# A change to a kernel

A Trainium2 kernel in raw Bass. Each change is traced through the code before it is run; then its result is given, and at the end why.

## The inputs

The reference program's inputs, by name, type and shape:

~~~text
x: float32 [32, 512, 512]
ctx_1024: float32 [32, 512, 512]
L0_xattn_q_norm_g: float32 [512]
L0_xattn_q_norm_b: float32 [512]
L0_xattn_kv_norm_g: float32 [512]
L0_xattn_kv_norm_b: float32 [512]
L0_xattn_Wq: float32 [512, 512]
L0_xattn_Wk: float32 [512, 512]
L0_xattn_Wv: float32 [512, 512]
L0_xattn_Wo: float32 [512, 512]
L0_xattn_bo: float32 [512]
~~~

## The kernel

This version passes the check below. Parts that the changes do not touch are left out, as marked.

~~~python
from contextlib import ExitStack
import concourse.bass as bass
from concourse import mybir
ALU = mybir.AluOpType
ACT = mybir.ActivationFunctionType
AX_X = mybir.AxisListType.X
AX_XY = mybir.AxisListType.XY
F32 = mybir.dt.float32
F32R = mybir.dt.float32r
P = 128
D = 512
NC = D // P
HEADS = 16
DH = D // HEADS
NZ = D // DH
HU = P // DH
NU = HEADS // HU
KROWS = 3 * DH
SROW = KROWS
SHIFTS = P - SROW
SCALE = float(DH) ** -0.5
EPS = 1e-5
PARTS = 3
OVER_BATCH = ("v", "o", "gelu", "res_add", "store", "res", "load", "ln", "la", "lv", "norm", "x", "first_res", "ob")
ORDER = {
    "pe": (
        "q*3 z st*2 v s st s st v s st*2 s v st s st s v s st*2 s v st s*2 st v st s st s st s st s pv s*2 pv m "
        "k*3 o*2",
        "st*2 o st*2 q st q*2 k st k st*2 k st x st s*2 pv s st*2 z st s x s st x st s st s x*2 pv s x s x s*2 x "
        "o*2 s*2 o s o s o s o m o*3",
        "k st s*2 k s st s st s st k st s st s z st s*2 st*2 s st s st s st s st s st*2 s*2 st pv*2 m q*3",
        "k st*2 k st*2 k st q st*2 q st q st*2 pv st*2 z st s*2 st*2 s st s*2 pv s*2 v s*2 v s*2 v s*2 v s*2 v s "
        "v m",
    ),
    "act": (
        "q st*10 norm v st*6 v split mh mx*3 k mx",
        "norm st*4 gelu st*2 q st*2 x st norm k st norm st norm st*2 x st x st*2 x norm x norm*2 x*3 gelu*2 mh "
        "mx*4 split",
        "gelu st*5 k st*11 mh split mx*4 q",
        "st*6 k st*6 q st*4 v*2 mh split mx*4",
    ),
    "dve": (
        "q zt s*2 ln s*2 zr la ln lv s*2 zb s*3 la lv s*4 cn ln s*2 la s md ln lv ln ml la*2 k ob",
        "lv ln lv ln la*2 q s x s k lv s ln zt s*2 x*2 lv zr s la lv x s x s*2 x*2 s zb s x s*2 ob s*3 ob md cn "
        "ml ob",
        "s*7 k s*7 zt s*2 zr zb cn md ml q",
        "k zt s*3 zr q s*2 zb s*11 md cn ml",
    ),
    "pool": (
        "ln*2 add split add ln add*2 res_add add*2",
        "ln*2 add*2 ln*3 add res_add add res_add add*2 split",
        "add*6 split",
        "add res_add add*5 split",
    ),
    "sp": (
        "load*8 rq rk store",
        "res rq rk store",
        "rk store rq",
        "first_res res store rq rk first_res",
    ),
}
def items(engine):
    orders = [order.split() for order in ORDER[engine]]
    early = sum(int(t.partition("*")[2] or 1) for t in orders[NU - 1] if t.partition("*")[0] == "v")
    steps, of_batch = [], {"v": early}
    for s, order in enumerate(orders):
        of_step, step = {}, []
        if s == NU - 1:
            of_batch["v"] = 0
        for token in order:
            kind, _, times = token.partition("*")
            for _i in range(int(times or 1)):
                count = of_batch if kind in OVER_BATCH else of_step
                i = count.get(kind, 0)
                count[kind] = i + 1
                if kind in ("st", "s"):
                    step.append((kind, i // NC, i % NC))
                elif engine == "pe" and kind in ("q", "k", "v", "o"):
                    step.append((kind, i // PARTS, i % PARTS))
                else:
                    step.append((kind, i, 0))
        steps.append(step)
    return steps
def first_of(plan, engine, s):
    return next(kind for kind, n, part in plan[engine][s] if kind in ("q", "k"))
PLAN = {engine: items(engine) for engine in ORDER}
for _n in range(2 * NC):
    _s = next(_i for _i in range(NU) if ("x", _n, 0) in PLAN["pe"][_i])
    _at = PLAN["pe"][_s].index(("x", _n, 0))
    assert _s > 1 or _s == 1 and _at > PLAN["pe"][1].index(("q" if _n < NC else "k", 0, PARTS - 1))
    for _i in range(_s, NU - 1):
        for _j, (_kind, _v, _part) in enumerate(PLAN["pe"][_i]):
            assert _n < NC or _kind != "v" or _i == _s and _j < _at
AFTER_ST = []
for _s in range(NU):
    _last = PLAN["pe"][_s].index(("st", NC - 1, HU - 1))
    AFTER_ST.append(next(_n for _kind, _n, _part in PLAN["pe"][_s][_last:] if _kind == "pv"))
GEN = []
GEN_AT = {}
for _s in range(NU):
    for _kind, _n, _part in PLAN["pe"][_s]:
# ... lines 102 to 105 left out
            _off = _s + {"q": 2, "k": 2, "m": 1, "z": -1}[_kind]
            GEN_AT[(_kind, _off % NU)] = len(GEN)
            GEN.append((_kind, _off // NU, _off % NU, NU))
assert len(GEN) % 2 == 0
def build(nc, x, ctx_in, q_g, q_b, kv_g, kv_b, wq, wk, wv, wo, bo, out):
    B = x.shape[0]
    with ExitStack() as es:
        def sb(name, shape, dt=F32):
            return es.enter_context(nc.sbuf_tensor(name, shape, dt))
        def ps(name):
            return es.enter_context(nc.psum_tensor(name, [P, D], F32))
        def sem(name):
            return es.enter_context(nc.semaphore(name))
        w_hl = {n: sb(f"w_{n}", [P, 2, NC, D], F32R) for n in "qkvo"}
        q_stack = sb("q_stack", [P, 2, HU, D], F32R)
        k_stack = sb("k_stack", [P, 2, HU, D], F32R)
        q_nat = sb("q_nat", [P, 2, D], F32R)
        k_nat = sb("k_nat", [P, 2, D], F32R)
        xt = {"x": sb("xT", [P, 2, NC, D], F32R), "c": sb("cT", [P, 2, NC, D], F32R)}
        v_sb = sb("v_sb", [P, NC, D])
        probs = sb("probs", [P, NC, HU, D])
        ctx_hl = sb("ctx_hl", [P, 2, NU, D], F32R)
        ctx_n = sb("ctx_n", [P, D])
        tok = sb("tok", [P, 2 * NC, D])
        res = sb("res", [P, 2, D])
        act_out = sb("act_out", [P, D])
        bias_all = sb("bias_all", [P, D])
        z_inv = sb("z_inv", [P, NZ])
        ident = sb("ident", [P, P])
        ones = sb("ones", [P, P])
        maxes = sb("maxes", [P, 2, P])
# ... lines 137 to 152 left out
        bias_v = sb("bias_v", [P, NU])
        norm_rows = sb("norm_rows", [4 * NC, P])
        norm_cols = sb("norm_cols", [P, 4, NC])
        score = [ps(f"score{i}") for i in range(NC)]
        ctx_ps = [ps(f"ctx{i}") for i in range(2)]
        gen = [ps(f"gen{i}") for i in range(2)]
        full = {k: sem(f"{k}_in_psum") for k in "vomzxqk"}
        free = {k: sem(f"{k}_out_of_psum") for k in "vomzxqk"}
        st_full = sem("st_full")
        s_full = sem("s_full")
        exp_done = sem("exp_done")
        max_done = sem("max_done")
        pv_done = sem("pv_done")
        q_hi = sem("q_hi")
# ... lines 167 to 172 left out
        stack_used = sem("stack_used")
        q_stacked = sem("q_stacked")
        k_stacked = sem("k_stacked")
        pool_added = sem("pool_added")
        ctx_read = sem("ctx_read")
# ... lines 178 to 192 left out
        w_loaded = {n: sem(f"w_{n}_loaded") for n in "qkvo"}
        cols_loaded = sem("cols_loaded")
        bias_mm = sem("bias_mm")
        bias_row = sem("bias_row")
        bias_turned = sem("bias_turned")
        bias_cols = sem("bias_cols")
        w_scaled = sem("w_scaled")
        bo_loaded = sem("bo_loaded")
        bo_mm = sem("bo_mm")
        bo_ready = sem("bo_ready")
# ... lines 203 to 210 left out
        def known(b):
            return isinstance(b, int)
        def raw(ap):
            return ap.bitcast(F32)
        def valid(b):
            return not known(b) or 0 <= b < B
        def wait(eng, s, value):
            assert known(value) or value.min_val > 0
            if not known(value) or value > 0:
                eng.wait_ge(s, value)
        def last(b):
            return known(b) and b == B - 1
        def score_of_o(n):
            return score[(n + 2) % NC]
        def o_bank(b, n):
            return score_of_o(n) if last(b) else gen_at("o", n)
        def unit(b, s, off):
            return b + (s + off) // NU, (s + off) % NU
        def gen_at(kind, n):
            return gen[GEN_AT[(kind, n)] % 2]
        def gen_bank(eng, b, kind, n):
            back = GEN_AT[(kind, n)] - 2
            while back > -3 * len(GEN):
                kind2, off, n2, per = GEN[back % len(GEN)]
                b2 = b + off + back // len(GEN)
                if valid(b2):
                    wait(eng, free[kind2], b2 * per + n2 + 1)
                    break
                back -= 2
            return gen_at(kind, n)
        def by_head(name, ap):
            return ap.rearrange("p (u j d) -> p u j d", j=HU, d=DH) if name in "qk" else ap
        def scaled(name, c):
            return v_sb[:, c, :] if name == "q" else tok[:, c, :]
        def by_dim(name, ap):
            return ap.rearrange("p (u d j) -> p u j d", j=HU, d=DH) if name in "qk" else ap
        def all_batches(eng, batch):
            batch(-1)
            batch(0)
            with eng.Fori(1, B - 1) as b:
                batch(b)
            batch(B - 1)
            batch(B)
        block = es.enter_context(nc.Block())
        @block.sync
        def _(sp):
            def prepare(b, s):
                if (b, s) == (-1, 1):
                    for n, (name, w) in enumerate((("q", wq), ("k", wk), ("v", wv), ("o", wo))):
                        sp.dma_start(probs[:, n], w.rearrange("(c p) n -> p c n", p=P)).then_inc(w_loaded[name], 16)
            def load_tile(b, i):
                if valid(b - 1):
                    wait(sp, full["x"], 8 * (b - 1) + i + 1)
                src = x_v[NC * b + i] if i < NC else c_v[NC * b + i - NC]
                sp.dma_start(tok[:, i, :], src).then_inc(tile_loaded[i], 16)
            def load_residual(b, i):
                if last(b):
                    wait(sp, full["x"], 8 * (B - 1) + i + 1)
                    sp.dma_start(tok[:, i, :], x_v[NC * b + i]).then_inc(tile_loaded[i], 16)
                    return
                wait(sp, stored[i % 2], 16 * (2 * b + i // 2))
                sp.dma_start(res[:, i % 2, :], x_v[NC * b + i]).then_inc(res_loaded[i % 2], 16)
            def restack(u, nat, stack, parts, done):
                for third, part in enumerate(parts):
                    sp.dma_start(raw(stack[DH * third:DH * (third + 1), u % 2, :, :]),
                                 raw(nat[:, part, :])).then_inc(done, 16)
            def batch(b):
                for s in range(NU):
                    if known(b):
                        prepare(b, s)
                    b1, u1 = unit(b, s, 1)
                    b2, u2 = unit(b, s, 2)
                    for kind, n, part in PLAN["sp"][s]:
                        if kind == "load" and valid(b + 1):
                            load_tile(b + 1, n)
                        if kind in ("rq", "rk") and valid(b2):
                            which = kind[1]
                            wait(sp, free[which], NU * b2 + u2 + 1)
                            wait(sp, stack_used, NU * b2 + u2 + 1)
                            if which == "q":
                                restack(u2, q_nat, q_stack, (0, 0, 1), q_stacked)
                            else:
                                restack(u2, k_nat, k_stack, (0, 1, 0), k_stacked)
                        if kind == "res" and valid(b - 1) and not last(b - 1):
                            load_residual(b - 1, 2 + n)
                        if kind == "first_res" and valid(b):
                            load_residual(b, n)
                            if last(b):
                                load_residual(b, n + 2)
                        if kind == "store" and valid(b - 1):
                            wait(sp, act_out_free, 4 * (b - 1) + n + 2)
                            src = tok[:, n, :] if last(b - 1) else res[:, n % 2, :]
                            sp.dma_start(out_v[NC * (b - 1) + n], src).then_inc(stored[n % 2], 16)
# ... lines 304 to 307 left out
        def _(pool):
# ... lines 309 to 321 left out
            pool.affine_select(out=low_row[:], in_=low_row[:], compare_op=ALU.is_ge, fill=1.0,
                               base=SROW + SHIFTS // 2 - 1, pattern=[[0, 1]], channel_multiplier=-1).then_inc(consts, 1)
            def prepare(b, s):
                if (b, s) == (-1, 2):
                    pool.wait_ge(cols_ready, 1)
                    for n, (name, gain) in enumerate((("q", 0), ("k", 2))):
                        pool.wait_ge(w_loaded[name], 16)
                        pool.wait_ge(full["x"], NC)
                        for c in range(NC):
                            pool.tensor_scalar(by_dim(name, scaled(name, c)), by_head(name, probs[:, n, c, :]),
                                               norm_cols[:, gain, c:c + 1], None, ALU.mult).then_inc(w_scaled, 1)
            def add(t, n):
                c, half = n // 2, n % 2
                heads = slice(HU // 2 * half, HU // 2 * (half + 1))
                wait(pool, exp_done, 16 * t + HU * (c + 1) + 2 * (half + 1))
                wait(pool, pv_done, 4 * t + c + 2)
                if c > 0:
                    wait(pool, pool_added, 6 * t + n - 1)
                pool.tensor_tensor(probs[:, c + 1, heads], probs[:, c + 1, heads], probs[:, c, heads],
                                   ALU.add).then_inc(pool_added, 1)
            def batch(b):
                for s in range(NU):
                    if known(b):
                        prepare(b, s)
                    bp, up = unit(b, s, -1)
                    for kind, n, part in PLAN["pool"][s]:
                        if kind == "add" and valid(b) and not (last(b) and s == NU - 1):
                            add(NU * b + s, n)
                        if kind == "ln" and valid(b + 1):
                            k = 8 * (b + 1) + n
                            wait(pool, ln_var, k + 1)
                            wait(pool, ln_done, k - 7)
                            pool.tensor_tensor(rstd[:, n:n + 1], var_eps[:, n:n + 1], minus_half[:],
                                               ALU.pow).then_inc(ln_rstd, 1)
                            wait(pool, ln_rstd, k + 1)
                            pool.tensor_tensor(neg_shift[:, n:n + 1], neg_mean[:, n:n + 1], rstd[:, n:n + 1],
                                               ALU.mult).then_inc(ln_shift, 1)
                        if kind == "res_add" and valid(b - 1) and not last(b - 1):
                            wait(pool, free["o"], 4 * (b - 1) + n + 1)
                            wait(pool, res_loaded[n % 2], 16 * (2 * (b - 1) + n // 2 + 1))
                            pool.tensor_tensor(res[:, n % 2], res[:, n % 2], act_out[:], ALU.add).then_inc(act_out_free, 1)
                        if kind == "split" and valid(bp):
                            wait(pool, ctx_hi, NU * bp + up + 1)
                            pool.tensor_tensor(ctx_hl[:, 1, up], ctx_n[:], raw(ctx_hl[:, 0, up]),
                                               ALU.subtract).then_inc(ctx_split, 1)
            all_batches(pool, batch)
        @block.scalar
        def _(act):
# ... lines 370 to 373 left out
            def high_weights(n, name, gain):
                act.wait_ge(w_loaded[name], 16)
                for c in range(NC):
                    if name in "qk":
                        act.wait_ge(w_scaled, NC * n + c + 1)
                        act.activation(w_hl[name][:, 0, c, :], scaled(name, c), ACT.Identity).then_inc(w_hi, 1)
                    else:
                        act.activation(w_hl[name][:, 0, c, :], probs[:, n, c, :], ACT.Identity,
                                       scale=1.0 if gain is None else norm_cols[:, gain, c:c + 1]).then_inc(w_hi, 1)
            def prepare(b, s):
                if (b, s) == (-1, 2):
                    act.wait_ge(cols_ready, 1)
                    high_weights(0, "q", 0)
                    high_weights(1, "k", 2)
                    act.wait_ge(bias_cols, 1)
                    act.wait_ge(mask_made, 2)
                if (b, s) == (-1, 3):
                    high_weights(2, "v", 2)
                    high_weights(3, "o", None)
            def batch(b):
                for s in range(NU):
# ... lines 395 to 398 left out
                    for kind, n, part in PLAN["act"][s]:
                        if kind in ("q", "k") and known(b) and kind == first_of(PLAN, "act", s):
                            prepare(b, s)
                        if kind == "st" and valid(b):
                            if n < 3 and part % 2 == 0:
                                wait(act, pool_added, 6 * (t - 1) + 2 * n + part // 2 + 1)
                            if n == 3 and part == 0:
                                wait(act, full["z"], t)
                            i = HU * n + part
                            wait(act, st_full, 16 * t + i + 1)
                            act.activation(probs[:, n, part, :], score[i % 2][:], ACT.Exp,
                                           scale=SCALE).then_inc(exp_done, 1)
                        if kind == "split" and valid(bp):
                            wait(act, ctx_read, NU * bp + up + 1)
                            if up == 0:
                                wait(act, full["o"], NC * b)
# ... lines 415 to 436 left out
                        if kind == "q" and valid(b2):
                            wait(act, full["q"], NU * b2 + u2 + 1)
                            wait(act, q_stacked, 48 * (NU * b2 + u2))
                            act.activation(q_nat[:, 0, :], gen_at("q", u2)[:], ACT.Identity,
                                           bias=bias_q[:, u2:u2 + 1]).then_inc(q_hi, 1)
                        if kind == "k" and valid(b2):
                            wait(act, full["k"], NU * b2 + u2 + 1)
                            wait(act, k_stacked, 48 * (NU * b2 + u2))
                            act.activation(k_nat[:, 0, :], gen_at("k", u2)[:], ACT.Identity,
                                           bias=bias_k[:, u2:u2 + 1]).then_inc(k_hi, 1)
                        if kind == "mh" and valid(b1):
                            wait(act, full["m"], NU * b1 + u1 + 1)
# ... lines 449 to 458 left out
        def _(dve):
# ... lines 460 to 468 left out
            def low_weights(n, name, gain):
                for c in range(NC):
                    dve.wait_ge(w_hi, NC * n + c + 1)
                    dst, high = w_hl[name][:, 1, c, :], raw(w_hl[name][:, 0, c, :])
                    if name in "qk":
                        dve.tensor_tensor(dst, scaled(name, c), high, ALU.subtract).then_inc(w_ready, 1)
                    elif gain is None:
                        dve.tensor_tensor(dst, probs[:, n, c, :], high, ALU.subtract).then_inc(w_ready, 1)
                    else:
                        dve.scalar_tensor_tensor(out=dst, in0=probs[:, n, c, :], scalar=norm_cols[:, gain, c:c + 1], in1=high,
                                                 op0=ALU.mult, op1=ALU.subtract).then_inc(w_ready, 1)
            def turned_row(n, name):
                dve.wait_ge(bias_mm, n + 1)
                for u in range(NU):
                    cols = slice(P * u, P * (u + 1))
                    mm = dve.tensor_copy(res[0:1, n, cols].rearrange("p (d j) -> p j d", j=HU),
                                         score[n][0:1, cols].rearrange("p (j d) -> p j d", d=DH))
                mm.then_inc(bias_row, 1)
            def prepare(b, s):
                if (b, s) == (-1, 2):
                    low_weights(0, "q", 0)
                    turned_row(0, "q")
                    turned_row(1, "k")
                    low_weights(1, "k", 2)
                    dve.wait_ge(bias_turned, 1)
                    dve.tensor_copy(bias_q[:], score[2][:, 0:NU])
                    dve.tensor_copy(bias_k[:], score[2][:, NU:2 * NU]).then_inc(bias_cols, 1)
                    dve.wait_ge(bias_mm, 3)
                    dve.tensor_copy(bias_v[:], ctx_ps[1][:, 0:NU]).then_inc(bias_cols, 1)
                    dve.wait_ge(bias_cols, 2)
                    dve.wait_ge(mask_made, 2)
                    for slot in range(2):
                        dve.tensor_copy(k_stack[SROW:P, slot, :, :],
                                        head_mask[SROW:P, :].unsqueeze(2).to_broadcast([SHIFTS, HU, D])).then_inc(mask_made, 1)
                if (b, s) == (-1, 3):
                    low_weights(2, "v", 2)
                if (b, s) == (0, 0):
                    dve.wait_ge(bo_mm, 1)
                    dve.tensor_copy(bias_all[:], ctx_ps[0][:]).then_inc(bo_ready, 1)
                    low_weights(3, "o", None)
                    dve.wait_ge(bo_ready, 1)
            def low_part(dst, psum, hi, done, bias=None):
                if bias is None:
                    dve.tensor_tensor(dst, psum, raw(hi), ALU.subtract).then_inc(done, 1)
                else:
                    dve.scalar_tensor_tensor(out=dst, in0=psum, scalar=bias, in1=raw(hi), op0=ALU.add,
                                             op1=ALU.subtract).then_inc(done, 1)
            def batch(b):
                for s in range(NU):
# ... lines 518 to 521 left out
                    for kind, n, part in PLAN["dve"][s]:
                        if kind in ("q", "k") and known(b) and kind == first_of(PLAN, "dve", s):
                            prepare(b, s)
                        if kind == "s" and valid(b1):
                            i = NC * n + part
                            if i == 0:
                                wait(dve, full["m"], t1 - 1)
                            wait(dve, s_full, 16 * t1 + i + 1)
                            dve.tensor_reduce(maxes[:, u1 % 2, SROW + i:SROW + i + 1], score[2 + i % 2][:], AX_X, ALU.max,
                                              negate=True).then_inc(max_done, 1)
                        if kind == "zt" and valid(bp):
                            wait(dve, full["z"], tp + 1)
                            wait(dve, ctx_split, tp)
                            dve.transpose(ctx_n[:], gen_at("z", up)[:]).then_inc(free["z"], 1)
# ... lines 536 to 542 left out
                        if kind == "cn" and valid(bp):
                            wait(dve, z_spread, tp + 1)
                            wait(dve, pv_done, 4 * tp + 4)
                            dve.tensor_tensor(ctx_n[:], ctx_ps[up % 2][:], ctx_n[:], ALU.mult).then_inc(ctx_read, 1)
                        if kind == "ln" and valid(b + 1):
                            wait(dve, tile_loaded[n], 16 * (b + 2))
                            dve.bn_stats(stats[:, n, :], tok[:, n, :]).then_inc(ln_stats, 1)
# ... lines 550 to 599 left out
        def _(pe):
# ... lines 601 to 604 left out
            def bias_row_chunk(n, name, shift, c):
                if c == 0:
                    pe.wait_ge(w_loaded[name], 16)
                mm = pe.matmul(score[n][0:1, :], norm_cols[:, shift, c:c + 1], probs[:, n, c, :], start=(c == 0),
                               stop=(c == NC - 1))
                if c == NC - 1:
                    mm.then_inc(bias_mm, 1)
            def prepare(kind, b, s):
                if (kind, b, s) == ("q", -1, 2):
                    for c in range(NC):
                        bias_row_chunk(1, "k", 3, c)
                    pe.wait_ge(w_loaded["v"], 16)
                    for u in range(NU):
                        for c in range(NC):
                            mm = pe.matmul(ctx_ps[1][:, u:u + 1], probs[:, 2, c, P * u:P * (u + 1)],
                                           norm_cols[:, 3, c:c + 1], start=(c == 0), stop=(c == NC - 1))
                    mm.then_inc(bias_mm, 1)
                    pe.wait_ge(bias_row, 2)
                    for n in range(2):
                        for u in range(NU):
                            mm = pe.matmul(score[2][:, NU * n + u:NU * n + u + 1], res[0:1, n, P * u:P * (u + 1)],
                                           ones[0:1, 0:1], start=True, stop=True)
                    mm.then_inc(bias_turned, 1)
                    pe.wait_ge(w_ready, 8)
                if (kind, b, s) == ("q", -1, 3):
                    pe.wait_ge(bias_cols, 2)
                    pe.wait_ge(w_loaded["o"], 16)
                    pe.wait_ge(bo_loaded, 16)
                    for u in range(NU):
                        pe.matmul(ctx_ps[0][:, :], bias_v[:, u:u + 1].to_broadcast([P, P]), probs[:, 3, u, :],
                                  start=(u == 0), stop=False)
                    pe.matmul(ctx_ps[0][:, :], ones[0:1, :], bias_all[0:1, :], start=False, stop=True).then_inc(bo_mm, 1)
                if kind == "v" and b + s // (NU - 1) == 0:
                    pe.wait_ge(w_ready, 12)
                if (kind, b, s) == ("st", 0, 0):
                    pe.wait_ge(mask_made, 4)
                    pe.wait_ge(bo_ready, 1)
                    pe.wait_ge(w_ready, 16)
            def last_products(tiles, chunks):
                for n in tiles:
                    for part, (hs, hm) in enumerate(((0, 0), (0, 1), (1, 0))):
                        for c in chunks:
                            mm = pe.matmul(score_of_o(n)[:, :], ctx_hl[:, hs, c, P * n:P * (n + 1)],
                                           w_hl["o"][:, hm, c, :], start=(part == 0 and c == 0),
                                           stop=(part == PARTS - 1 and c == NC - 1))
                    if NC - 1 in chunks:
                        mm.then_inc(full["o"], 1)
            def product(bank, stationary, moving, part):
                hs, hm = ((0, 0), (0, 1), (1, 0))[part]
                for c in range(NC):
                    mm = pe.matmul(bank[:, :], stationary(hs, c), moving(hm, c), start=(part == 0 and c == 0),
                                   stop=(part == PARTS - 1 and c == NC - 1))
                return mm
            def batch(b):
                for s in range(NU):
# ... lines 660 to 663 left out
                    for kind, n, part in PLAN["pe"][s]:
# ... lines 665 to 668 left out
                        if kind == "st" and valid(b):
                            i = HU * n + part
                            if i == 0:
                                wait(pe, shift_rows, NC * (t + 1))
                            wait(pe, exp_done, 16 * t + i - 1)
                            pe.matmul(score[i % 2][:, :], k_stack[:, s % 2, part, P * n:P * (n + 1)],
                                      q_stack[:, s % 2, part, :], start=True, stop=True).then_inc(st_full, 1)
                        if kind == "s" and valid(b1):
                            i = NC * n + part
                            if i == 0:
                                wait(pe, q_stacked, 48 * (t1 + 1))
                                wait(pe, k_stacked, 48 * (t1 + 1))
                            wait(pe, max_done, 16 * t1 + i - 1)
                            pe.matmul(score[2 + i % 2][:, :], q_stack[0:KROWS, u1 % 2, n, P * part:P * (part + 1)],
                                      k_stack[0:KROWS, u1 % 2, n, :], start=True, stop=True).then_inc(s_full, 1)
                        if (kind, n) == ("pv", 1) and last(b) and s == NU - 1:
                            wait(pe, max_done, 16 * NU * B)
                            wait(pe, ctx_split, NU * B - 2)
                            last_products((0, 1), (0, 1))
                        if kind == "pv" and valid(b):
                            wait(pe, exp_done, 16 * t + 8 * n + 8)
                            if n == 0:
                                wait(pe, ctx_read, t - 1)
                            if s == 0:
                                wait(pe, free["v"], 4 * b + 2 * n + 2)
                            for c in (2 * n, 2 * n + 1):
                                for j in range(HU):
                                    lo = P * s + DH * j
                                    mm = pe.matmul(ctx_ps[s % 2][DH * j:DH * (j + 1), :], v_sb[:, c, lo:lo + DH],
                                                   probs[:, c, j, :], start=(c == 0), stop=(c == NC - 1))
                                    if n == AFTER_ST[s] and c % 2 == 0 and j == 0:
                                        mm.then_inc(stack_used, 1)
                                mm.then_inc(pv_done, 1)
                        if kind == "z" and valid(bp):
# ... lines 703 to 766 left out
_INS = ["x", "ctx_1024", "L0_xattn_q_norm_g", "L0_xattn_q_norm_b", "L0_xattn_kv_norm_g", "L0_xattn_kv_norm_b",
        "L0_xattn_Wq", "L0_xattn_Wk", "L0_xattn_Wv", "L0_xattn_Wo", "L0_xattn_bo"]
def kernel(**inputs):
# ... lines 770 to 774 left out
    for name in _INS:
        a = np.ascontiguousarray(inputs[name])
        arrays[f"in_{name}"] = a
        args.append(nc.dram_tensor(f"in_{name}", a.shape, mybir.dt.from_np(a.dtype), kind="ExternalInput").ap())
    shape = arrays["in_x"].shape
    args.append(nc.dram_tensor("out_0", shape, F32, kind="ExternalOutput").ap())
# ... lines 781 to 784 left out
~~~

## The check

Each version is built for the chip and then run in the instruction-level simulator with its race detector on. The run must end, and the outputs must be finite and agree with the reference within bounds. A version can fail by a data race, a semaphore race, a deadlock, NaN or inf, wrong values, a read of memory that it has not written, or a refusal by the build. The simulator fills memory that was never written with NaN and refuses most reads of bytes that still belong to an earlier tile.

## Change 1, to the kernel above

~~~diff
--- before.py
+++ after.py
@@ -21,6 +21,8 @@
 SCALE = float(DH) ** -0.5
 EPS = 1e-5
 PARTS = 3
+NGEN = 3
+NSCORE = 4
 OVER_BATCH = ("v", "o", "gelu", "res_add", "store", "res", "load", "ln", "la", "lv", "norm", "x", "first_res", "ob")
 ORDER = {
     "pe": (
@@ -95,6 +97,9 @@
 for _s in range(NU):
     _last = PLAN["pe"][_s].index(("st", NC - 1, HU - 1))
     AFTER_ST.append(next(_n for _kind, _n, _part in PLAN["pe"][_s][_last:] if _kind == "pv"))
+SCORES = [[(_kind, HU * _n + _part) for _kind, _n, _part in PLAN["pe"][_s] if _kind in ("st", "s")] for _s in range(NU)]
+SCORE_AT = {(_s, *_item): _i for _s in range(NU) for _i, _item in enumerate(SCORES[_s])}
+PER_STEP = 2 * NC * HU
 GEN = []
 GEN_AT = {}
 for _s in range(NU):
@@ -106,7 +111,9 @@
             _off = _s + {"q": 2, "k": 2, "m": 1, "z": -1}[_kind]
             GEN_AT[(_kind, _off % NU)] = len(GEN)
             GEN.append((_kind, _off // NU, _off % NU, NU))
-assert len(GEN) % 2 == 0
+def bank_before(i, count, banks):
+    batch, at = divmod(i, count)
+    return i - banks if at >= banks else batch * count - 1 - (count - 1 - at) % banks
 def build(nc, x, ctx_in, q_g, q_b, kv_g, kv_b, wq, wk, wv, wo, bo, out):
     B = x.shape[0]
     with ExitStack() as es:
@@ -153,9 +160,9 @@
         bias_v = sb("bias_v", [P, NU])
         norm_rows = sb("norm_rows", [4 * NC, P])
         norm_cols = sb("norm_cols", [P, 4, NC])
-        score = [ps(f"score{i}") for i in range(NC)]
-        ctx_ps = [ps(f"ctx{i}") for i in range(2)]
-        gen = [ps(f"gen{i}") for i in range(2)]
+        score = [ps(f"score{i}") for i in range(NSCORE)]
+        ctx_ps = ps("ctx")
+        gen = [ps(f"gen{i}") for i in range(NGEN)]
         full = {k: sem(f"{k}_in_psum") for k in "vomzxqk"}
         free = {k: sem(f"{k}_out_of_psum") for k in "vomzxqk"}
         st_full = sem("st_full")
@@ -220,24 +227,39 @@
                 eng.wait_ge(s, value)
         def last(b):
             return known(b) and b == B - 1
-        def score_of_o(n):
-            return score[(n + 2) % NC]
+        def last_bank(n):
+            if n < 2:
+                return gen[(GEN_AT[("z", NU - 1)] + 1 + n) % NGEN]
+            return score[n]
         def o_bank(b, n):
-            return score_of_o(n) if last(b) else gen_at("o", n)
+            return last_bank(n) if last(b) else gen_at("o", n)
         def unit(b, s, off):
             return b + (s + off) // NU, (s + off) % NU
         def gen_at(kind, n):
-            return gen[GEN_AT[(kind, n)] % 2]
+            return gen[GEN_AT[(kind, n)] % NGEN]
         def gen_bank(eng, b, kind, n):
-            back = GEN_AT[(kind, n)] - 2
+            back = bank_before(GEN_AT[(kind, n)], len(GEN), NGEN)
             while back > -3 * len(GEN):
                 kind2, off, n2, per = GEN[back % len(GEN)]
                 b2 = b + off + back // len(GEN)
                 if valid(b2):
                     wait(eng, free[kind2], b2 * per + n2 + 1)
                     break
-                back -= 2
+                back = bank_before(back, len(GEN), NGEN)
             return gen_at(kind, n)
+        def score_at(s, kind, i):
+            return score[(PER_STEP * s + SCORE_AT[(s, kind, i)]) % NSCORE]
+        def score_bank(eng, b, s, kind, i):
+            back = bank_before(PER_STEP * s + SCORE_AT[(s, kind, i)], PER_STEP * NU, NSCORE)
+            while back > -2 * PER_STEP * NU:
+                b2, s2 = b + back // (PER_STEP * NU), back % (PER_STEP * NU) // PER_STEP
+                kind2, i2 = SCORES[s2][back % PER_STEP]
+                b3, u3 = unit(b2, s2, 0 if kind2 == "st" else 1)
+                if valid(b3):
+                    wait(eng, exp_done if kind2 == "st" else max_done, 16 * (NU * b3 + u3) + i2 + 1)
+                    break
+                back = bank_before(back, PER_STEP * NU, NSCORE)
+            return score_at(s, kind, i)
         def by_head(name, ap):
             return ap.rearrange("p (u j d) -> p u j d", j=HU, d=DH) if name in "qk" else ap
         def scaled(name, c):
@@ -406,7 +428,7 @@
                                 wait(act, full["z"], t)
                             i = HU * n + part
                             wait(act, st_full, 16 * t + i + 1)
-                            act.activation(probs[:, n, part, :], score[i % 2][:], ACT.Exp,
+                            act.activation(probs[:, n, part, :], score_at(s, "st", i)[:], ACT.Exp,
                                            scale=SCALE).then_inc(exp_done, 1)
                         if kind == "split" and valid(bp):
                             wait(act, ctx_read, NU * bp + up + 1)
@@ -494,7 +516,7 @@
                     dve.tensor_copy(bias_q[:], score[2][:, 0:NU])
                     dve.tensor_copy(bias_k[:], score[2][:, NU:2 * NU]).then_inc(bias_cols, 1)
                     dve.wait_ge(bias_mm, 3)
-                    dve.tensor_copy(bias_v[:], ctx_ps[1][:, 0:NU]).then_inc(bias_cols, 1)
+                    dve.tensor_copy(bias_v[:], score[3][:, 0:NU]).then_inc(bias_cols, 1)
                     dve.wait_ge(bias_cols, 2)
                     dve.wait_ge(mask_made, 2)
                     for slot in range(2):
@@ -504,7 +526,7 @@
                     low_weights(2, "v", 2)
                 if (b, s) == (0, 0):
                     dve.wait_ge(bo_mm, 1)
-                    dve.tensor_copy(bias_all[:], ctx_ps[0][:]).then_inc(bo_ready, 1)
+                    dve.tensor_copy(bias_all[:], ctx_ps[:]).then_inc(bo_ready, 1)
                     low_weights(3, "o", None)
                     dve.wait_ge(bo_ready, 1)
             def low_part(dst, psum, hi, done, bias=None):
@@ -527,7 +549,7 @@
                             if i == 0:
                                 wait(dve, full["m"], t1 - 1)
                             wait(dve, s_full, 16 * t1 + i + 1)
-                            dve.tensor_reduce(maxes[:, u1 % 2, SROW + i:SROW + i + 1], score[2 + i % 2][:], AX_X, ALU.max,
+                            dve.tensor_reduce(maxes[:, u1 % 2, SROW + i:SROW + i + 1], score_at(s, "s", i)[:], AX_X, ALU.max,
                                               negate=True).then_inc(max_done, 1)
                         if kind == "zt" and valid(bp):
                             wait(dve, full["z"], tp + 1)
@@ -543,7 +565,7 @@
                         if kind == "cn" and valid(bp):
                             wait(dve, z_spread, tp + 1)
                             wait(dve, pv_done, 4 * tp + 4)
-                            dve.tensor_tensor(ctx_n[:], ctx_ps[up % 2][:], ctx_n[:], ALU.mult).then_inc(ctx_read, 1)
+                            dve.tensor_tensor(ctx_n[:], ctx_ps[:], ctx_n[:], ALU.mult).then_inc(ctx_read, 1)
                         if kind == "ln" and valid(b + 1):
                             wait(dve, tile_loaded[n], 16 * (b + 2))
                             dve.bn_stats(stats[:, n, :], tok[:, n, :]).then_inc(ln_stats, 1)
@@ -616,7 +638,7 @@
                     pe.wait_ge(w_loaded["v"], 16)
                     for u in range(NU):
                         for c in range(NC):
-                            mm = pe.matmul(ctx_ps[1][:, u:u + 1], probs[:, 2, c, P * u:P * (u + 1)],
+                            mm = pe.matmul(score[3][:, u:u + 1], probs[:, 2, c, P * u:P * (u + 1)],
                                            norm_cols[:, 3, c:c + 1], start=(c == 0), stop=(c == NC - 1))
                     mm.then_inc(bias_mm, 1)
                     pe.wait_ge(bias_row, 2)
@@ -631,9 +653,9 @@
                     pe.wait_ge(w_loaded["o"], 16)
                     pe.wait_ge(bo_loaded, 16)
                     for u in range(NU):
-                        pe.matmul(ctx_ps[0][:, :], bias_v[:, u:u + 1].to_broadcast([P, P]), probs[:, 3, u, :],
+                        pe.matmul(ctx_ps[:, :], bias_v[:, u:u + 1].to_broadcast([P, P]), probs[:, 3, u, :],
                                   start=(u == 0), stop=False)
-                    pe.matmul(ctx_ps[0][:, :], ones[0:1, :], bias_all[0:1, :], start=False, stop=True).then_inc(bo_mm, 1)
+                    pe.matmul(ctx_ps[:, :], ones[0:1, :], bias_all[0:1, :], start=False, stop=True).then_inc(bo_mm, 1)
                 if kind == "v" and b + s // (NU - 1) == 0:
                     pe.wait_ge(w_ready, 12)
                 if (kind, b, s) == ("st", 0, 0):
@@ -644,7 +666,7 @@
                 for n in tiles:
                     for part, (hs, hm) in enumerate(((0, 0), (0, 1), (1, 0))):
                         for c in chunks:
-                            mm = pe.matmul(score_of_o(n)[:, :], ctx_hl[:, hs, c, P * n:P * (n + 1)],
+                            mm = pe.matmul(last_bank(n)[:, :], ctx_hl[:, hs, c, P * n:P * (n + 1)],
                                            w_hl["o"][:, hm, c, :], start=(part == 0 and c == 0),
                                            stop=(part == PARTS - 1 and c == NC - 1))
                     if NC - 1 in chunks:
@@ -670,31 +692,31 @@
                             i = HU * n + part
                             if i == 0:
                                 wait(pe, shift_rows, NC * (t + 1))
-                            wait(pe, exp_done, 16 * t + i - 1)
-                            pe.matmul(score[i % 2][:, :], k_stack[:, s % 2, part, P * n:P * (n + 1)],
+                            pe.matmul(score_bank(pe, b, s, "st", i)[:, :], k_stack[:, s % 2, part, P * n:P * (n + 1)],
                                       q_stack[:, s % 2, part, :], start=True, stop=True).then_inc(st_full, 1)
                         if kind == "s" and valid(b1):
                             i = NC * n + part
                             if i == 0:
                                 wait(pe, q_stacked, 48 * (t1 + 1))
                                 wait(pe, k_stacked, 48 * (t1 + 1))
-                            wait(pe, max_done, 16 * t1 + i - 1)
-                            pe.matmul(score[2 + i % 2][:, :], q_stack[0:KROWS, u1 % 2, n, P * part:P * (part + 1)],
+                            pe.matmul(score_bank(pe, b, s, "s", i)[:, :], q_stack[0:KROWS, u1 % 2, n, P * part:P * (part + 1)],
                                       k_stack[0:KROWS, u1 % 2, n, :], start=True, stop=True).then_inc(s_full, 1)
                         if (kind, n) == ("pv", 1) and last(b) and s == NU - 1:
-                            wait(pe, max_done, 16 * NU * B)
                             wait(pe, ctx_split, NU * B - 2)
+                            for kind2, count in (("z", NU * B - 1), ("m", NU * B), ("q", NU * B), ("k", NU * B),
+                                                 ("x", 2 * NC * B), ("v", NC * B), ("o", NC * (B - 1))):
+                                wait(pe, free[kind2], count)
                             last_products((0, 1), (0, 1))
                         if kind == "pv" and valid(b):
                             wait(pe, exp_done, 16 * t + 8 * n + 8)
                             if n == 0:
-                                wait(pe, ctx_read, t - 1)
+                                wait(pe, ctx_read, t)
                             if s == 0:
                                 wait(pe, free["v"], 4 * b + 2 * n + 2)
                             for c in (2 * n, 2 * n + 1):
                                 for j in range(HU):
                                     lo = P * s + DH * j
-                                    mm = pe.matmul(ctx_ps[s % 2][DH * j:DH * (j + 1), :], v_sb[:, c, lo:lo + DH],
+                                    mm = pe.matmul(ctx_ps[DH * j:DH * (j + 1), :], v_sb[:, c, lo:lo + DH],
                                                    probs[:, c, j, :], start=(c == 0), stop=(c == NC - 1))
                                     if n == AFTER_ST[s] and c % 2 == 0 and j == 0:
                                         mm.then_inc(stack_used, 1)
~~~

### Trace

1. The diff, in order.
 - Constants: `NGEN = 3`, `NSCORE = 4`.
 - `SCORES`, `SCORE_AT`, `PER_STEP = 32`: positions of `st` and `s` items in each PE step.
 - The evenness assert goes; `bank_before` is added.
 - PSUM: `score` 4 banks, `ctx_ps` goes from 2 banks to 1, `gen` from 2 to 3.
 - `last_bank`, `gen_at`, `gen_bank`, `score_at`, `score_bank`: bank choice and the waits on `free[...]`, `exp_done`, `max_done`.
 - ACT Exp and DVE `tensor_reduce` read through `score_at`.
 - `bias_v` goes through `score[3]`; the `bo` product goes through the single `ctx_ps`.
 - `cn` reads the single `ctx_ps`.
 - PE `st`/`s` use `score_bank`; the final `last_products` gets new `free` waits in place of `max_done`.
 - PE `pv` waits `ctx_read` for `t` instead of `t - 1` and writes the single bank. `ORDER` is untouched.

2. PSUM space: 4 + 1 + 3 = 8 tensors of [P, 512] F32, 2 KiB each. The Trainium skill's PSUM page gives 8 banks of 2 KiB per partition, so this fits exactly.

3. Does the ring of three `gen` banks close over a batch? The PE groups per batch are z 4, m 4, q 4, k 4, v 4, o 4, x 8, which is 32. The appends to `GEN` are partly left out, but one entry per group gives 32, and 32 % 3 = 2, so the ring restarts unevenly. `bank_before(0, 32, 3)` = -1 - 31 % 3 = -2, index 30, and 30 % 3 = 0. For 1: -1 - 30 % 3 = -1, index 31, bank 1. For 2: -1 - 29 % 3 = -3, index 29, bank 2. For a middle index, 17 gives 14, both bank 2. Each is the nearest previous user of the same bank. Closed by the `else` arm of `bank_before`.

4. Does the score ring name the right earlier reader? Each step has 16 `st` and 16 `s`, and 128 % 4 = 0. A previous `st` of step s2 belongs to unit (b2, s2), an `s` to the unit after it, as `unit(b2, s2, 0 if kind2 == "st" else 1)` says. The wait value `16 * (NU * b3 + u3) + i2 + 1` is that item's own increment. Invalid units in batch -1 are skipped by walking back again. ACT and DVE reads use the same s and i. This closes on `score_bank`.

5. Startup banks: `score[3]` now holds the `bias_v` columns. PE increments `bias_mm` after the last of them, DVE waits `bias_mm` 3 and increments `bias_cols`, and PE waits `bias_cols` 2 in `("q", -1, 3)`. The first valid `s` is in step (-1, 3) and follows the first `q` in `PLAN["pe"][3]`. The call site of `prepare` is left out; `first_of` suggests the step's first `q` or `k`, here a `k`, which also precedes that `s`. `ctx_ps` is read by DVE before `bo_ready`, which PE awaits at `("st", 0, 0)`, ahead of the first `pv`. No clash appears.

6. Final products: `GEN_AT[("z", 3)]` is the z of step 0, second in `GEN`, index 1. So `last_bank(0)` is gen[2] and `last_bank(1)` is gen[0], while the last z keeps gen[1]. The added waits cover every earlier consumer: z to 4B-1, m, q and k to 4B, x to 8B, v to 4B, o to 4(B-1). All of those groups precede this point in PE order. Tiles 2 and 3 use score[2] and score[3]; their call is left out.

7. Now the single context bank. PE `pv` with n == 0 has `wait(pe, ctx_read, t)`. `ctx_read` rises only in DVE `cn`, once per unit, and `cn` of step s serves unit s - 1 (`valid(bp)`, `tp`). The definition of `t` is left out, but `exp_done, 16 * t + ...` next to pool's `add(NU * b + s, n)` makes it NU*b + s. So `pv` of step t needs the `cn` that DVE executes within the same step t. The question is whether DVE can get to that `cn` before PE passes `pv`.

8. Step (0, 0): t = 0, no wait. In step (b, 0) with b ≥ 1, DVE has 2+2+2+3+4 = 13 `s` before `cn`. PE has 14 `s` before its first `pv`. The reductions before `cn` are all fed, so this step has no cycle from them.

9. Step (0, 1): t = 1, so PE waits `ctx_read >= 1`. PE order up to that `pv` is "st*2 o st*2 q st q*2 k st k st*2 k st x st s*2 pv". Only two `s` matmuls are issued, so `s_full` reaches 16 * 2 + 2 = 34 for unit 2 (t1 = 2).
 DVE order in that step is "lv ln lv ln la*2 q s x s k lv s ln zt s*2 ... s*3 ob md cn ml ob". The `s` before `cn` are 1+1+1+2+1+1+2+1+1+2+3 = 16. The third has i = 2 and executes `wait(dve, s_full, 16 * t1 + i + 1)`, which is 35.

10. Can anything else supply the value 35? `st_full` is a separate semaphore, and `s_full` is incremented only on the PE `s` matmul. The third one follows `pv` in the PE stream. PE cannot step over its own wait, since its program is a sequence of waits and matmuls; the LDWEIGHTS pull-ahead in the Trainium skill's TensorE page moves no MATMUL. Nor can DVE reach `cn` without the third reduction: its stream is in order too. Is the first `cn` perhaps in an earlier step? At (0, 0), `bp` is -1, and `valid(bp)` is false. So `ctx_read` is 0 when PE waits for 1.

11. The cycle is: PE `pv` (0,1) waits on DVE `cn` (0,1), which follows the DVE `s` with i = 2, which waits on PE `s` i = 2, which follows that `pv`. Before the change the value was t - 1 = 0, so `wait` emitted nothing here, and in later steps the needed `cn` lay one step back. The old two banks gave that distance.

12. Other steps, briefly. Step 2: PE places `pv*2` after its 16 `s`, and DVE's `cn` after 16 `s`; that is consistent. Step 3: PE's first `pv` comes before any `s` of the step, while DVE has 3+2+11 = 16 `s` before `cn`. It is the same cycle wherever the next unit is valid.

13. Weighing: the bank rings, startup moves and final waits hold as far as printed. The stricter `ctx_read` wait against an unchanged `ORDER` closes a cycle at (0, 1) that no timing avoids, and it comes before any output. The wait itself prevents an overwrite race on the single bank, so no race takes its place. The forecast is a hang of PE against DVE in the first batch.

Verdict before the run: it deadlocks (chance of passing: 3 in 100).

### Result

The version deadlocked.

~~~text
DeadlockException: Deadlock detected!
simulate(): machine quiescent with 51 timeline(s) still parked — deadlock:
  core 0 I-112: parked on SemWait { wait: SyncWait { sync_type: semaphore, id: 126, ant_name: Some("stack_used"), wait_mode: sem_ge_imm, wait_value: Some(4), wait_reg: None }, receive_overhead_ns: 0 }
  core 0 I-1195: parked on SemWait { wait: SyncWait { sync_type: semaphore, id: 114, ant_name: Some("st_full"), wait_mode: sem_ge_imm, wait_value: Some(27), wait_reg: None }, receive_overhead_ns: 8 }
  core 0 I-2466: parked on SemWait { wait: SyncWait { sync_type: semaphore, id: 115, ant_name: Some("s_full"), wait_mode: sem_ge_imm, wait_value: Some(35), wait_reg: None }, receive_overhead_ns: 7 }
[cut]
~~~

## Trying a fix

Steps 9 to 11 found this cycle, and step 13 weighed it. I-2466 is parked on s_full for 35, the third reduction of unit 2. The stack_used and st_full waits are starved behind it. Step 12's second case needs mending too. Also, PE places z after the first pv in steps 1 and 3, so cn needs both orders changed.

~~~diff
--- before.py
+++ after.py
@@ -87,4 +87,14 @@
     return next(kind for kind, n, part in plan[engine][s] if kind in ("q", "k"))
 PLAN = {engine: items(engine) for engine in ORDER}
+for _s in range(NU):
+    _pe, _dve = PLAN["pe"][_s], PLAN["dve"][_s]
+    _pv, _z = _pe.index(("pv", 0, 0)), _pe.index(("z", 0, 0))
+    if _z > _pv:
+        _pe.insert(_pv, _pe.pop(_z))
+        _chain = [(_kind, 0, 0) for _kind in ("zt", "zr", "zb", "cn")]
+        _dve[:] = [_item for _item in _dve if _item not in _chain]
+        _n = sum(_item[0] == "s" for _item in _pe[:_pv])
+        _at = _dve.index(("s", _n // NC, _n % NC))
+        _dve[_at:_at] = _chain
 for _n in range(2 * NC):
     _s = next(_i for _i in range(NU) if ("x", _n, 0) in PLAN["pe"][_i])
~~~

In steps 1 and 3, z now precedes the first pv, and DVE runs zt, zr, zb and cn before the first reduction that PE issues after that pv. Steps 0 and 2 already agree. The generic group order and bank counts stay. The left-out zr and zb bodies likely carry their own waits, but an adjacent zt and zr could expose a missing one. A startup or final-bank race may also have been hidden. The closed order outweighs these. Chance of passing: 81 in 100.

The patched version passed the check.

The run confirms that moving `z` ahead of the first `pv`, and DVE's chain through `cn` ahead of the reductions issued after it, cures the deadlock; the patched version was not run on a chip. The single context bank and both rings stay. Given up is the spacing of reductions between `zt`, `zr`, `zb` and `cn` in steps 1 and 3. Steps 1 and 3 were not tested apart. The bodies of `zr` and `zb` were guessed at.

## Why change 1 failed

The rule comes from the code: each engine issues its instructions in the order of its list in `PLAN`, so whatever the releasing instruction needs must not come after the wait that it releases. With one `ctx_ps`, `pv` has to wait for the `cn` of the unit before. Until the change, the second bank protected these lines: the `cn` that was awaited lay a step further back. A chip would hang too, since the waits in the code cannot be met in any timing.

The trace in hindsight. Steps 9 to 11 decided it, and the counts and the predicted value in them hold. Step 8's 13 and 14, and step 12's 16, recount correctly.

Step 12 is incomplete for step 3: there `z` too follows the first `pv` on PE while `zt` precedes `cn` on DVE, so the last batch would block even with no next unit (not run). The same edge in step 1 was missed.

Steps 3 and 6 rested on left-out `GEN` lines, step 5 on the left-out call of `prepare`, and step 7 inferred `t`. The deadlock settles only the `ctx_read` question. The patched version leaves the bank rings, the startup moves and the final waits as they were. Its `z` passes no other `gen` group, so the order in `GEN` likely stays as well. Its pass supports steps 3 to 6 in the runs made, though it tests none of them alone.

To carry over. When a double-buffered PSUM bank becomes single and its reuse wait tightens by one unit, walk the static orders of the engines involved through each step of the schedule whose order differs and where the wait is active, and check that everything the releasing instruction needs is issued before the waiting one.
